# A change to a kernel

A Trainium2 kernel in raw Bass. Each change is traced through the code before it is run; then its result is given, and at the end why.

## The kernel

This version passes the check below. Parts that the changes do not touch are left out, as marked.

~~~python
from contextlib import ExitStack
import numpy as np
import concourse.bass as bass
from concourse import mybir
F32 = mybir.dt.float32
BF16 = mybir.dt.bfloat16
I32 = mybir.dt.int32
U8 = mybir.dt.uint8
ALU = mybir.AluOpType
ACT = mybir.ActivationFunctionType
AX_X = mybir.AxisListType.X
P = 128
B, S = 2, 1024
TOK = B * S
CH = 512
NCH = TOK // CH
H, HD = 16, 8
GH = 4
NG = H // GH
# ... lines 20 to 23 left out
NT0 = -(-CH // QT)
HID0, HID1 = 384, 512
NJ0, NJ1 = HID0 // P, HID1 // P
QSCALE = 1.0 / 127.0
DS, KW = 16, 4
# ... lines 29 to 35 stand in the diff
    return min(max(QT * t - WIN, 0), CH - P)
def win_queries(t):
    return QT * t, min(QT * (t + 1), CH)
def shape_constants():
    p = np.arange(P)
    f = np.float32
    same = lambda w: (p[:, None] // w == p[None, :] // w).astype(f)
    c = {}
    c["center"] = (np.eye(P) - 1.0 / P).astype(f)
    c["mean"] = np.full((P, P), 1.0 / P, f)
    rows = np.zeros((2, P, 2 * H), f)
    for n in range(2):
        rows[n, :, n * H:(n + 1) * H] = p[:, None] // HD == np.arange(H)[None, :]
# ... lines 49 to 55 left out
    for g in range(GH):
        for a in range(NG):
            pick[32 * g + HD, a, :, a, g] = 1
    c["pick"] = pick.reshape(P, NG * 32)
    c["ident"] = np.eye(P, dtype=f)
    c["headmask"] = (p[:, None] // HD == np.arange(H)[None, :]).astype(f)
    m = np.zeros((P, CH), f)
    for t in range(NT0):
        q0, q1 = win_queries(t)
        ok = np.abs(win_start(t) + p[:, None] - np.arange(q0, q1)[None, :]) <= WIN
        m[:, q0:q1][ok] = 1
    c["window"] = m
    oh = np.zeros((P, DS // 4, 32), f)
# ... lines 69 to 74 stand in the diff
    i = p[:, None].astype(np.float64)
    strip = np.ones((P, 2 * S - P), f)
    strip[:, S - P:S] = np.exp(-2 * LAMBDA * np.maximum(p[None, :] - i, 0))
    c["strip"] = strip
    c["fixT"] = np.tile(np.exp(-2 * LAMBDA * np.maximum(i - p[None, :], 0)), (1, GH)).astype(f)
    return c
def build(nc, W, out, last_stage=8):
    ctx = ExitStack()
    with ctx:
        def sb(name, shape, dt=F32):
            return ctx.enter_context(nc.sbuf_tensor(name, shape, dt))
        sems = {}
        def sem(name):
            if name not in sems:
                sems[name] = ctx.enter_context(nc.semaphore(name))
            return sems[name]
        PS = ctx.enter_context(nc.psum_tensor("PS", [P, 8, CH], F32))
        XP = sb("XP", [P, TOK])
        XR = sb("XR", [P, TOK])
        XN = sb("XN", [P, TOK])
        SQ = sb("SQ", [P, NCH, CH])
# ... lines 96 to 101 left out
        def load(name, width, dt=F32):
            if name in early_at:
                t = arena[:, early_at[name]:early_at[name] + 4 * width].bitcast(dt)
            else:
                t = sb("w_" + name, [P, width], dt)
            loads.append((t, name))
            return t
        center, mean, ident = load("center", P), load("mean", P), load("ident", P)
# ... lines 110 to 120 left out
        winb, bin_ = load("winb", 2 * P), load("binb", 2)
        wsT, bs_ = load("wsT", P), load("bs", 1)
        woT, bo_ = load("woT", P), load("bob", 1)
        N_EARLY = len(loads)
        w1T, w2T = load("w1T", HID1), load("w2T", HID1)
        h1T, h2T = load("h1T", NJ1 * HID1), load("h2T", NJ1 * HID1)
        w3T = load("w3T", HID1)
        scl = load("scl", 4 * NJ1 + 1)
        wqkv1, wlow = load("wqkv1", 3 * P), load("wlow", 3 * P)
        wo1 = load("wo1", NG * P)
        fixT = load("fixT", GH * P)
        minT = load("minT", 6 * P)
# ... lines 133 to 139 stand in the diff
        def place(free, dt=F32, at=None):
            size = int(np.prod(free)) * (2 if dt == BF16 else 4)
            if at is None:
                at = arena_at[0]
                arena_at[0] += size
            assert at + size <= ARENA, (at, size)
            v = arena[:, at:at + size].bitcast(dt)
            if len(free) == 2:
                v = v.rearrange("p (a b) -> p a b", a=free[0])
            if len(free) == 3:
                v = v.rearrange("p (a b c) -> p a b c", a=free[0], b=free[1])
            if len(free) == 4:
                v = v.rearrange("p (a b c d) -> p a b c d", a=free[0], b=free[1], c=free[2])
            return v
# ... lines 154 to 159 left out
        x_ready = sem("x_ready")
        eps_col = sb("eps_col", [P, 1])
        x_in, w_first, w_a0, w_in, w_late = (sem(n) for n in ("x_in", "w_first", "w_a0", "w_in", "w_late"))
        consts_ready, ffn0_ready = sem("consts_ready"), sem("ffn0_ready")
        load_parts = ((w_first, 0, N_FIRST), (w_a0, N_FIRST, N_A0), (w_in, N_A0, N_EARLY), (w_late, N_EARLY, len(loads)))
        def wait_loads(eng, part):
            s, n0, n1 = load_parts[part]
            eng.wait_ge(s, 16 * (n1 - n0))
        def apart(eng):
            eng.sem_inc(passed[eng.engine], 1)
# ... lines 170 to 174 left out
        ln_moved, ln_inverse, ln_spread = sem("ln_moved"), sem("ln_inverse"), sem("ln_spread")
# ... lines 176 to 184 left out
        def ln_pe(t, k, stage, src=None):
            src = src if src is not None else XP if stage < 2 else XR
# ... lines 187 to 200 left out
            for c, bank in enumerate(LN_BANKS[k]):
                t.wait_ge(ln_inverse, 2 * k + c // 2 + 1)
                for w in range(NW):
                    at = ln_at(bank) + w
                    mm = spread_column(t, PS[:, bank, w * P:(w + 1) * P], VAR[:, 1, c // 2, at:at + 1])
                mm.then_inc(ln_spread, 1)
        def ln_act(a, k, dst=None):
# ... lines 208 to 217 left out
        def ln_dve(v, k, dst=None, affine=None):
            dst = XN if dst is None else dst
# ... lines 220 to 248 left out
        def spread_sums_pe(t, bank, a, rsum, done):
            for w in range(NW):
                for g in range(GH):
                    row = 32 * w + GH * a + g
                    mm = t.matmul(PS[32 * g:32 * g + 32, bank, w * P:(w + 1) * P],
                                  ident[:, row:row + 1].broadcast_to((P, 32)), rsum, start=True, stop=True,
                                  skip_group_check=True)
# ... lines 256 to 273 left out
        SBANK = [0, 1, 6, 7]
        def a0_prep_pe(t):
            for c in range(NCH + 1):
                if c < NCH:
# ... lines 278 to 285 left out
                    for w in range(NT0):
                        k0 = c * CH + win_start(w)
                        mm = t.matmul(PS[:, 2 + w // 4, (w % 4) * P:(w % 4 + 1) * P], XN[:, k0:k0 + P],
                                      qkvT[:, 2 * P:3 * P], start=(w % 4 == 0), stop=(w % 4 == 3 or w == NT0 - 1),
                                      skip_group_check=True)
                    mm.then_inc(a0_v, 1)
                if c > 0:
# ... lines 293 to 295 left out
                    for n in range(2):
                        for w in range(NW):
                            at = (2 * w + n) * P
# ... lines 299 to 301 left out
                if c < NCH:
# ... lines 303 to 307 left out
                    for n, sq in enumerate((QS, KS)):
                        for w in range(NW):
                            mm = t.matmul(PS[32 * w:32 * w + 32, 4 + c % 2, 0:P], normrows[:, 32 * n:32 * n + 32],
                                          sq[:, w * P:(w + 1) * P], start=(n == 0), stop=(n == 1),
                                          skip_group_check=True)
# ... lines 313 to 373 left out
        def a0_heads_pe(t, i, j):
# ... lines 375 to 377 left out
            for hp in range(10):
                if hp < 8:
                    t.wait_ge(a0_s_free, c * 8 + hp + 1)
                    for h in (2 * hp, 2 * hp + 1):
                        bank = SBANK[h % 4]
                        t.wait_ge(a0_kz, c * H + h + 1)
                        for w in range(NT0):
                            q0, q1 = win_queries(w)
# ... lines 386 to 388 left out
                if hp >= 2:
# ... lines 390 to 395 left out
                    for w in range(NT0):
                        q0, q1 = win_queries(w)
                        for h in (2 * pr, 2 * pr + 1):
                            g = h % GH
                            mm = t.matmul(PS[32 * g:32 * g + 32, 2 + (h // GH) % 2, q0:q1], VW[j][:, w, h, :],
                                          E0[:, pr % 4, h % 2, q0:q1], start=(w == 0), stop=(w == NT0 - 1),
                                          skip_group_check=True)
# ... lines 403 to 430 left out
        def a0_dve(v):
# ... lines 432 to 447 left out
            def norm_o(c, j, a):
                v.wait_ge(a0_bc, c * NG + a + 1)
                bank = A0_SPREAD[j][a % len(A0_SPREAD[j])]
# ... lines 451 to 520 left out
        def f0_dve(v, use, natural):
# ... lines 522 to 527 left out
            def down(c, j):
                v.wait_ge(f0_y, NCH * use + c + 1)
                if natural:
                    dst = XR[:, bass.ds((c - j) * CH, S)].rearrange("p (a two) -> p a two", two=2)[:, :, j]
# ... lines 532 to 650 left out
        def f1_dve(v, use):
            with v.Fori(0, NCH // 2) as i:
                for j in range(2):
                    for b in range(NJ1):
                        m = NJ1 * NCH * use + NJ1 * (i * 2 + j) + b
                        v.wait_ge(f1_silu, m + 1)
                        v.scalar_tensor_tensor(out=F1_H[0][:, j, b, :], in0=PS[:, 2 + b % 2, :],
                                               scalar=scl[:, S_W2 + b:S_W2 + b + 1], in1=F1_SG[:, b % 2, :],
                                               op0=ALU.mult, op1=ALU.mult).then_inc(f1_h_free, 1)
                for j in range(2):
                    c = i * 2 + j
                    v.wait_ge(f1_y, NCH * use + c + 1)
                    v.scalar_tensor_tensor(out=XR[:, chunk(c)], in0=PS[:, 4 * j, :], scalar=scl[:, S_W3:S_W3 + 1],
                                           in1=XR[:, chunk(c)], op0=ALU.mult, op1=ALU.add).then_inc(x_ready, 1)
# ... lines 665 to 674 stand in the diff
        SPL = pt_at[1][:, 0:4 * 3 * CH].rearrange("p (v k s) -> p v k s", v=4, k=3), pt_at[0]
# ... lines 676 to 684 stand in the diff
        mscr = nc.dram_tensor("mscr", (NGRP * 2, GH, S), BF16).ap()
        a1_qkv, a1_kv, a1_lat, a1_latc, a1_kr = sem("a1_qkv"), sem("a1_kv"), sem("a1_lat"), sem("a1_latc"), sem("a1_kr")
# ... lines 687 to 711 stand in the diff
                x = XN[:, c * CH:(c + 1) * CH]
                t.wait_ge(ln_free, ln_count(4, c))
                if c > 0:
                    t.wait_ge(a1_ver, 4 * c - 2)
                t.matmul(PS[:, 0, :], wqkv1[:, 0:P], x, start=True, stop=True)
# ... lines 717 to 721 left out
                t.wait_ge(ln_free, ln_count(4, NCH - 1))
                t.wait_ge(a1_v, c + 1)
                t.matmul(PS[:, 3, :], wlow[:, P:2 * P], LAT, start=True, stop=True)
                for w in range(CH // P):
                    mm = t.matmul(PS[:, 4, w * P:(w + 1) * P], LAT[:, w * P:(w + 1) * P], wlow[:, 2 * P:3 * P],
# ... lines 727 to 732 stand in the diff
            def take_latent(c):
                a.wait_ge(a1_lat, c + 1)
                nc.scalar.copy(LAT, PS[:, 2, :]).then_inc(a1_latc, 1)
            def split(c):
                if c > 1:
                    a.wait_ge(a1_stored[c % 2], 64)
                for v in range(4):
                    a.wait_ge(a1_ver, 4 * c + v + 1)
                    nc.scalar.copy(SPL[c % 2][:, v, 0, :], V32[c % 2][:, v, :]).then_inc(a1_hi, 1)
# ... lines 742 to 744 left out
                for v in range(4):
                    a.wait_ge(a1_r1, 4 * c + v + 1)
                    nc.scalar.copy(SPL[c % 2][:, v, 1, :], V32[c % 2][:, v, :]).then_inc(a1_mid, 1)
# ... lines 748 to 751 left out
        def a1_prep_dve(v):
            v.wait_ge(a1_tab, 48)
            with v.Fori(0, B) as b:
                for j in range(2):
                    c = b * 2 + j
                    v.wait_ge(a1_qkv, c + 1)
                    for n, tab in ((0, FALL), (1, RISE), (2, RISE), (3, FALL)):
                        v.wait_ge(a1_lo_free, 4 * c + n + 1)
                        if n == 2:
                            v.wait_ge(a1_kr, c + 1)
                        v.scalar_tensor_tensor(out=V32[j][:, n, :], in0=PS[:, 0 if n < 2 else 3, :],
                                               scalar=SCALE if n < 2 else 1.0, in1=tab[:, j * CH:(j + 1) * CH],
                                               op0=ALU.mult, op1=ALU.mult).then_inc(a1_ver, 1)
                    v.tensor_copy(XN[:, chunk(c)], PS[:, 4, :]).then_inc(a1_v, 1)
# ... lines 766 to 781 stand in the diff
                nc.gpsimd.memset(VG[:, sl, :, :, HD:HD + 1], 1.0).then_inc(a1_vg0, 1)
            g.wait_ge(a1_vg0, 3)
        def a1_prep_pool(g):
            g.wait_ge(ln_inverse, 2 * 5)
            with g.Fori(0, NCH // 2) as i:
                for j in range(2):
                    for v in range(4):
                        g.wait_ge(a1_mid, 4 * (i * 2 + j) + v + 1)
                        nc.gpsimd.tensor_tensor(SPL[j][:, v, 2, :], V32[j][:, v, :], SPL[j][:, v, 1, :],
                                                ALU.subtract).then_inc(a1_lo_free, 1)
        def a1_pool(g):
# ... lines 793 to 895 stand in the diff
            return ON[:, c // 2 * NG + a, c % 2 * CH:(c % 2 + 1) * CH]
        def project_pe(t, c, st):
            if st == 0:
                sums_pe(t, A1_SUM[c // 2], lambda a: output(c, a), a1_sum)
            if 1 <= st <= NG:
                a = st - 1
                t.wait_ge(a1_rs, c + 1)
                banks = A1_SPREAD[c // 2]
                t.wait_ge(a1_inv, 2 + NG * c + a + 1 - len(banks))
                spread_sums_pe(t, banks[a % len(banks)], a, RSUM[:, 0, :], a1_bc)
            if 2 <= st <= NG + 1:
                a = st - 2
                if a == 0:
                    t.wait_ge(x_ready, 1 + NCH * 4 + c)
                t.wait_ge(a1_inv, 2 + NG * c + a + 1)
                mm = t.matmul(PS[:, A1_OUT[c // 2], :], wo1[:, a * P:(a + 1) * P], output(c, a), start=(a == 0), stop=(a == NG - 1))
                if a == NG - 1:
                    mm.then_inc(a1_y, 1)
        def project_dve(v, c, st):
            if st == 1:
                v.wait_ge(a1_sum, c + 1)
                v.reciprocal(RSUM[:, 0, :], PS[:, A1_SUM[c // 2], 0:P]).then_inc(a1_rs, 1)
            if 1 <= st <= NG:
                a = st - 1
                v.wait_ge(a1_bc, NG * c + a + 1)
                v.tensor_tensor(output(c, a), output(c, a), PS[:, A1_SPREAD[c // 2][a % len(A1_SPREAD[c // 2])], :], ALU.mult).then_inc(a1_inv, 1)
            if st == NG + 2:
# ... lines 923 to 1025 stand in the diff
        def a1_sp(sp):
            sp.wait_ge(x_ready, 1 + NCH * 4)
            for dst, name in ((STRIP, "strip"), (FALL, "fall"), (RISE, "rise")):
                sp.dma_start(dst, W[name]).then_inc(a1_tab, 16)
            def stores(c):
                b, j = c // 2, c % 2
                for v in range(4):
# ... lines 1033 to 1079 stand in the diff
        XA, DT, DU, SZ, YY = place([TOK]), place([TOK]), place([TOK]), place([TOK]), place([TOK])
        SG, SS = place([TOK]), place([TOK])
        CV = place([2, CH])
        HP_ = place([2, CH])
        BCP = place([3, TOK], BF16)
        BR = place([CH])
        DA, DBX, HH = place([4, CH]), place([2, CH]), place([4, CH])
        HC_ = place([4, CH])
        HL = place([DS])
        AN = place([DS])
        STT_, MV, GS = place([B, 2 * 6]), place([B, 2]), place([B, 8])
        m_norm = (HN, (mvec[:, 0:1], mvec[:, 1:2]))
        V_CW, V_CB, V_GG, V_GB, V_D, V_A = 2, 2 + KW, 3 + KW, 4 + KW, 5 + KW, 6 + KW
        m_p, m_x, m_z, m_abs, m_sg, m_gate = (sem(f"m_{x}") for x in ("p", "x", "z", "abs", "sg", "gate"))
        m_conv, m_silu, m_exp, m_ln, m_dt = (sem(f"m_{x}") for x in ("conv", "silu", "exp", "ln", "dt"))
        m_du, m_bc, m_an, m_done, m_pad = (sem(f"m_{x}") for x in ("du", "bc", "an", "done", "pad"))
        m_hp, m_ys = sem("m_hp"), sem("m_ys")
        m_bb, m_cb, m_da, m_dbx, m_st, m_hc = (sem("m_bb"), sem("m_cb"), sem("m_da"), sem("m_dbx"), sem("m_st"), sem("m_hc"))
        m_hl, m_sy, m_y, m_gn, m_gt, m_gd, m_yn, m_out, m_tmp = (sem(f"m_{x}") for x in (
# ... lines 1099 to 1110 left out
        def m_prep_act(a):
            a.wait_ge(m_pad, 1)
            for c in range(NCH):
                b, j = c // 2, c % 2
                at = slice(c * CH, (c + 1) * CH)
# ... lines 1116 to 1138 left out
        def m_prep_dve(v):
            v.memset(XC[:, :, 0:KW - 1], 0.0).then_inc(m_pad, 1)
            for c in range(NCH):
                b, j = c // 2, c % 2
                at = slice(c * CH, (c + 1) * CH)
# ... lines 1144 to 1164 left out
            for c in range(NCH):
                at = slice(c * CH, (c + 1) * CH)
# ... lines 1167 to 1270 left out
        def m_tail_dve(v):
# ... lines 1272 to 1282 left out
            for b in range(B):
# ... lines 1284 to 1298 left out
                for j in range(2):
                    c = 2 * b + j
                    v.tensor_scalar(YY[:, chunk(c)], YY[:, chunk(c)], g[:, 6:7], g[:, 7:8], ALU.mult,
                                    ALU.subtract).then_inc(m_tmp, 1)
                    v.wait_ge(m_tmp, c + 1)
                    v.tensor_tensor(YY[:, chunk(c)], YY[:, chunk(c)], SZ[:, chunk(c)], ALU.mult).then_inc(m_yn, 1)
            for c in range(NCH):
                v.wait_ge(m_out, c + 1)
                v.tensor_tensor(CV[:, c % 2, :], PS[:, c % 4, :], XN[:, chunk(c)], ALU.add).then_inc(m_tmp, 1)
                v.wait_ge(m_tmp, NCH + c + 1)
                v.tensor_tensor(XR[:, chunk(c)], XR[:, chunk(c)], CV[:, c % 2, :], ALU.add).then_inc(x_ready, 1)
# ... lines 1310 to 1326 left out
        def m_act(a):
            m_prep_act(a)
            m_scan_act(a)
            m_tail_act(a)
        def m_dve(v):
# ... lines 1332 to 1339 stand in the diff
        @block.sync
        def _(sp):
            sp.dma_start(XP[:], W["xT"]).then_inc(x_in, 16)
            for done, n0, n1 in load_parts:
                for t, name in loads[n0:n1]:
                    sp.dma_start(t if name in early_at else t[:], W[name]).then_inc(done, 16)
            if last_stage > 4:
                a1_sp(sp)
            sp.wait_ge(x_ready, 1 + NCH * last_stage)
            sp.dma_start(out, (XR if last_stage > 1 else XP)[:]).then_inc(out_done, 16)
            sp.wait_ge(out_done, 16)
        @block.tensor
        def _(t):
# ... lines 1353 to 1383 left out
        def _(a):
# ... lines 1385 to 1413 left out
        def _(v):
# ... lines 1415 to 1453 left out
        def _(g):
            g.wait_ge(consts_ready, 3)
            for k in range((1, 1, 2, 3, 4, 5, 6, 8, 9)[last_stage]):
                ln_pool(g, k)
                if k == 0:
# ... lines 1459 to 1467 stand in the diff
                if k == 7:
                    g.wait_ge(ln_inverse, 2 * 8)
                    m_scan_pool(g)
                    g.wait_ge(m_hp, 2 + NCH * NPAIR)
def pad_heads(w):
    n = w.shape[1]
    r = np.zeros((P, NG, n), w.dtype)
    for h in range(H):
        r[32 * (h % GH):32 * (h % GH) + HD, h // GH] = w[h * HD:(h + 1) * HD]
    return r.reshape(P, NG * n)
def kernel(**inputs):
# ... lines 1479 to 1493 left out
    rows = lambda a: a.T.reshape(NJ1, P, -1).transpose(1, 0, 2).reshape(P, -1)
# ... lines 1495 to 1526 left out
~~~

## The check

Each version is built for the chip and then run in the instruction-level simulator with its race detector on. The run must end, and the outputs must be finite and agree with the reference within bounds. A version can fail by a data race, a semaphore race, a deadlock, NaN or inf, wrong values, a read of memory that it has not written, or a refusal by the build. The simulator fills memory that was never written with NaN and refuses most reads of bytes that still belong to an earlier tile.

## Change 1, to the kernel above

~~~diff
--- before.py
+++ after.py
@@ -29,7 +29,7 @@
 NKT = S // P
 LAMBDA = 0.01
 KP = 48
-MROW = 96
+MROWS = 2
 NGRP = B * NG
 NEG = -1.0e30
 def win_start(t):
@@ -69,6 +69,10 @@
     for i in range(DS // 4):
         oh[:, i, i] = 1.0 / P
     c["statecol"] = oh.reshape(P, -1)
+    neg = np.zeros((P, P), f)
+    for half in range(2):
+        neg[64 * half + KP:64 * half + KP + MROWS] = -1
+    c["negrow"] = neg
     t = np.arange(S, dtype=np.float64) - S // 2
     c["fall"] = np.tile(np.exp(-LAMBDA * t), (P, 1)).astype(f)
     c["rise"] = np.tile(np.exp(LAMBDA * t), (P, 1)).astype(f)
@@ -133,7 +137,8 @@
         mout = load("mout", 2 * P)
         mvec = load("mvec", 2 + KW + 1 + 2 + 1 + DS)
         groupmean, statecol = load("groupmean", P), load("statecol", (DS // 4) * 32)
-        identb = sb("identb", [P, P], BF16)
+        negrow = load("negrow", P)
+        identb, negb = sb("identb", [P, P], BF16), sb("negb", [P, P], BF16)
         ffn0 = sb("ffn0", [P, 3 * HID0])
         tiny = sb("tiny", [P, 32])
         arena_at = [0]
@@ -665,10 +670,10 @@
         arena_at[0] = 0
         ON = place([NGRP, S])
         assert arena_at[0] == PK_AT
-        PK = place([2, GH, 4, S], BF16)
+        NSLOT = 4
+        PK = place([NSLOT, 2, 4, S], BF16)
         VG = place([2, NKT, GH, 32])
         PT = place([2, GH, CH])
-        PD = place([2, GH * P])
         arena_at[0] = 0
         V32 = SQ, place([4, CH])
         pt_at = (place([4, 3, CH], BF16), PT.rearrange("p a g s -> p (a g s)").bitcast(BF16))
@@ -676,9 +681,9 @@
         KV, LAT = place([CH]), place([CH])
         FALL, RISE = place([S]), place([S])
         STRIP = XP[:, 0:2 * S - P]
-        JUNK = SQ[:, 2:4, :].rearrange("p a b -> p (a b)").bitcast(BF16).rearrange("p (a b) -> p a b", a=4)
-        MX = SQ[:, 0, 0:P]
-        MH = SQ[:, 1, 0:P].bitcast(BF16).rearrange("p (k q) -> p k q", k=2)
+        JUNK = SQ[:, 2:4, :].rearrange("p a b -> p (a b)").bitcast(BF16).rearrange("p (a b) -> p a b", a=2)
+        MX = SQ[:, 0, 0:2 * P].rearrange("p (a b) -> p a b", a=2)
+        MH = SQ[:, 1, 0:2 * P].bitcast(BF16).rearrange("p (a k q) -> p a k q", a=2, k=2)
         VT = XN[:].rearrange("p (t a g d) -> p t a g d", t=TOK // P, a=NG, g=GH)
         scr = nc.dram_tensor("scr", (2, 3, B, P, 2, S), BF16).ap()
         scr_heads = scr.rearrange("s k b (a g d) v t -> s k (b a) g d (v t)", a=NG, g=GH)
@@ -687,25 +692,34 @@
         a1_ver, a1_hi, a1_r1, a1_mid, a1_lo_free = sem("a1_ver"), sem("a1_hi"), sem("a1_r1"), sem("a1_mid"), sem("a1_lo_free")
         a1_v, a1_tab, a1_zero = sem("a1_v"), sem("a1_tab"), sem("a1_zero")
         a1_stored = sem("a1_stored_even"), sem("a1_stored_odd")
-        pk_in = [[sem(f"pk_in{sl}{g}") for g in range(GH)] for sl in range(2)]
+        pk_in = [[sem(f"pk_in{sl}{g}") for g in range(GH)] for sl in range(NSLOT)]
         pk_m, p1_s, p1_free = sem("pk_m"), sem("p1_s"), sem("p1_free")
         m_c, m_t, m_h, m_l, m_w = sem("m_c"), sem("m_t"), sem("m_h"), sem("m_l"), sem("m_w")
         dg_s, dg_fix, dg_m, dg_free = sem("dg_s"), sem("dg_fix"), sem("dg_m"), sem("dg_free")
+        dg_even, a1_neg = sem("dg_even"), sem("a1_neg")
         s_s, s_free, pv_free, o_free, vg_in = sem("s_s"), sem("s_free"), sem("pv_free"), sem("o_free"), sem("vg_in")
         a1_bc, a1_inv, a1_y, a1_vg0 = sem("a1_bc"), sem("a1_inv"), sem("a1_y"), sem("a1_vg0")
         a1_sum, a1_rs = sem("a1_sum"), sem("a1_rs")
         SCALE = 1.0 / float(np.sqrt(P))
         NT1 = GH * NKT
-        S_BANKS, P1_BANKS = (0, 1, 4), (5, 6, 7)
         NS = 2 * NKT
-        PV0 = NS + 2
-        P10 = 2 + 2 * NT1 * NGRP
-        DG_PER = NKT
         PACKS = 6
-        def is_diag(s):
-            return s < NS and s % NKT // (NKT // 2) == s // NKT
-        def diag_index(s):
-            return sum(is_diag(r) for r in range(s))
+        NSTEP, NUNIT = NGRP * NS, NGRP * NT1
+        LEAD = NT1 + 8
+        S_BANKS, D_BANK, O_BANK, P1_PAIRS = (0, 1), 2, 3, (4, 6)
+        HEADS = (0, 2, 1, 3)
+        RING = [e for u in range(NUNIT) for e in
+                [("unit", u)] + ([("maxima", u // NT1 - 1)] if u % NT1 == 0 and u > 0 else [])] + [("maxima", NGRP - 1)]
+        RING_AT = {e: r for r, e in enumerate(RING)}
+        def row0(g):
+            return 64 * (g % 2)
+        def packed(n, g, v, cols, rows):
+            return PK[row0(g):row0(g) + rows, n % NSLOT, g // 2, v, cols]
+        def key_tile(s):
+            hf, i = divmod(s, NKT)
+            return NKT // 2 * (hf if i % 2 == 0 else 1 - hf) + i // 2
+        def is_diag(T):
+            return T % 2 == 0
         def a1_prep_pe(t):
             wait_loads(t, 3)
             for c in range(NCH):
@@ -727,6 +741,8 @@
                                   start=True, stop=True, skip_group_check=True)
                 mm.then_inc(a1_kr, 1)
         def a1_prep_act(a):
+            wait_loads(a, 3)
+            nc.scalar.copy(negb[:], negrow[:]).then_inc(a1_neg, 1)
             def take_kv(c):
                 a.wait_ge(a1_qkv, c + 1)
                 nc.scalar.copy(KV, PS[:, 1, :]).then_inc(a1_kv, 1)
@@ -766,16 +782,13 @@
                     for n in range(4):
                         v.wait_ge(a1_hi, 4 * c + n + 1)
                         v.tensor_tensor(V32[j][:, n, :], V32[j][:, n, :], SPL[j][:, n, 0, :], ALU.subtract).then_inc(a1_r1, 1)
-        def a1_zeros(g, r, norms):
-            if r == 32:
-                g.wait_ge(x_ready, 1 + NCH)
-            g.wait_ge(ln_inverse, 2 * norms)
-            nc.gpsimd.memset(PK[r:r + 32].rearrange("p a g v s -> p (a g v s)").bitcast(F32), 0.0).then_inc(a1_zero, 1)
-            g.wait_ge(a1_zero, r // 32)
+        def a1_minus_ones(g):
+            g.wait_ge(x_ready, 1 + NCH)
+            g.wait_ge(ln_inverse, 2 * 2)
+            for i, (r, side) in enumerate(((32, 2), (32, 3), (96, 2), (96, 3))):
+                nc.gpsimd.memset(PK[r:r + KP + MROWS - 32, :, :, side, :], -1.0).then_inc(a1_zero, 1)
+                g.wait_ge(a1_zero, i + 1)
         def a1_ones(g):
-            for sl in range(2):
-                nc.gpsimd.memset(PK[MROW:MROW + 2, sl, :, 2:4, :], -1.0).then_inc(a1_zero, 1)
-            g.wait_ge(a1_zero, 4)
             nc.gpsimd.memset(VG[:, :, :, :, :].rearrange("p a k g d -> p (a k g d)"), 0.0).then_inc(a1_vg0, 1)
             g.wait_ge(a1_vg0, 1)
             for sl in range(2):
@@ -793,103 +806,136 @@
             a1_prep_pool(g)
             g.wait_ge(a1_v, 1 + NCH)
             g.wait_ge(a1_vg0, 3)
-            with g.Fori(0, B) as b:
-                with g.Fori(0, NG // 2) as i:
-                    for sl in range(2):
-                        n = b * NG + i * 2 + sl
-                        g.wait_ge(pv_free, PV0 + NS * (n - 1))
-                        src = XN[:, bass.ds(b * S, S)].rearrange("p (t a w) -> p t a w", t=NKT, a=NG)
-                        src = src[:, :, bass.ds(i * 2 + sl, 1), :]
-                        src = src.rearrange("p t a (g d) -> p t (a g) d", g=GH)
-                        nc.gpsimd.tensor_copy(VG[:, sl, :, :, 0:HD], src).then_inc(vg_in, 1)
-        P1_FROM, P1_TO = 1, 14
-        def p1_tiles(s):
-            at = lambda k: min(max(k - P1_FROM, 0), P1_TO - P1_FROM) * NT1 // (P1_TO - P1_FROM)
-            return range(at(s), at(s + 1))
-        def p1_tile_pe(t, n, sl, tt, turn):
-            g, q = tt // NKT, tt % NKT
-            if q == 0:
-                t.wait_ge(pk_in[sl][g], 16 * PACKS * (turn + 1))
+            for n in range(NGRP):
+                b, a_ = divmod(n, NG)
+                if n >= 2:
+                    g.wait_ge(pv_free, NS * (n - 1))
+                src = VT[:, b * NKT:(b + 1) * NKT, a_, :, :]
+                nc.gpsimd.tensor_copy(VG[:, n % 2, :, :, 0:HD], src).then_inc(vg_in, 1)
+        def unit_of(u):
+            m, k = divmod(u, NT1)
+            return m, 2 * (k // 16) + 1 - k % 2, k % 16 // 2
+        def ring_wait(t, e):
+            r = RING_AT[e]
+            if r >= 2:
+                kind, i = RING[r - 2]
+                t.wait_ge(p1_free if kind == "unit" else m_l, i + 1)
+            return P1_PAIRS[r % 2]
+        def unit_pe(t, u, half):
+            m, g, q = unit_of(u)
+            bank = P1_PAIRS[RING_AT["unit", u] % 2] + half
+            if half == 0:
+                ring_wait(t, ("unit", u))
+                if q == 0:
+                    t.wait_ge(pk_in[m % NSLOT][g], 16 * PACKS * (m // NSLOT + 1))
             edge = P * (q + 1)
-            for half in range(2):
-                k = 2 * tt + half
-                t.wait_ge(p1_free, P10 - 2 + 2 * NT1 * n + max(k, 2))
-                bank = P1_BANKS[k % 3]
-                lo, hi = half * CH, (half + 1) * CH
-                for v, k0, k1 in ((0, lo, min(hi, edge)), (1, max(lo, edge), hi)):
-                    if k0 < k1:
-                        mm = t.matmul(PS[:, bank, k0 - lo:k1 - lo], PK[0:MROW, sl, g, v, q * P:(q + 1) * P],
-                                      PK[0:MROW, sl, g, 2 + v, k0:k1], start=True, stop=True, skip_group_check=True)
+            lo, hi = half * CH, (half + 1) * CH
+            for v, k0, k1 in ((0, lo, min(hi, edge)), (1, max(lo, edge), hi)):
+                if k0 < k1:
+                    mm = t.matmul(PS[:, bank, k0 - lo:k1 - lo], packed(m, g, v, slice(q * P, (q + 1) * P), KP),
+                                  packed(m, g, 2 + v, slice(k0, k1), KP), start=True, stop=True, skip_group_check=True)
+            if half == 1:
                 mm.then_inc(p1_s, 1)
-        def p1_tile_dve(v, n, tt):
-            q = tt % NKT
-            for half in range(2):
-                k = 2 * tt + half
-                v.wait_ge(p1_s, 2 * NT1 * n + k + 1)
-                apart(v)
-                at = S - P - q * P + half * CH
-                v.tensor_tensor_reduce(JUNK[:, k % 3, :], PS[:, P1_BANKS[k % 3], :], STRIP[:, at:at + CH], 1.0, -3.0e38,
-                                       ALU.mult, ALU.max, MX[:, half * NT1 + tt:half * NT1 + tt + 1]).then_inc(p1_free, 1)
-        def maxima_pe(t, n):
-            t.wait_ge(m_c, n + 1)
-            t.transpose(PS[:, P1_BANKS[0], 0:P], MX, ident[:]).then_inc(m_t, 1)
-        def maxima_dve(v, n):
-            v.wait_ge(p1_free, P10 + 2 * NT1 * (n + 1))
-            v.tensor_tensor(MX[:, 0:NT1], MX[:, 0:NT1], MX[:, NT1:2 * NT1], ALU.max).then_inc(m_c, 1)
-            v.wait_ge(m_t, n + 1)
-            v.tensor_copy(MH[0:NT1, 0, :], PS[0:NT1, P1_BANKS[0], 0:P]).then_inc(m_h, 1)
-            v.wait_ge(m_h, n + 1)
-            v.tensor_tensor(MH[0:NT1, 1, :], PS[0:NT1, P1_BANKS[0], 0:P], MH[0:NT1, 0, :], ALU.subtract).then_inc(m_l, 1)
-        def segments(s):
-            hf, kt = s // NKT, s % NKT
-            q0, q1 = hf * CH, (hf + 1) * CH
-            d0, d1 = kt * P, (kt + 1) * P
-            out_, at = [], 0
-            for v, a_, b_ in ((1, q0, min(q1, d0)), (0, max(q0, d1), q1)):
-                if a_ < b_:
-                    out_.append((v, at, a_, b_))
-                    at += b_ - a_
-            return out_, at
-        def diag_pe(t, n, sl, s):
-            kt = s % NKT
-            t.wait_ge(dg_free, DG_PER * n + diag_index(s) + 1)
-            for g in range(GH):
-                mm = t.matmul(PS[:, 2, g * P:(g + 1) * P], PK[0:MROW, sl, g, 2, kt * P:(kt + 1) * P],
-                              PK[0:MROW, sl, g, 0, kt * P:(kt + 1) * P], start=(g == 0), stop=False,
-                              skip_group_check=True)
-            mm.then_inc(dg_s, 1)
-        def diag_max_pe(t, n, sl, s):
-            kt = s % NKT
-            t.wait_ge(dg_fix, DG_PER * n + diag_index(s) + 1)
-            for g in range(GH):
-                mm = t.matmul(PS[:, 2, g * P:(g + 1) * P], PK[MROW:MROW + 2, sl, g, 2, kt * P:(kt + 1) * P],
-                              PK[MROW:MROW + 2, sl, g, 0, kt * P:(kt + 1) * P], start=False, stop=True,
-                              skip_group_check=True)
-            mm.then_inc(dg_m, 1)
-        def scores_pe(t, n, sl, s, g):
-            kt = s % NKT
-            k = GH * s + g
-            t.wait_ge(s_free, NS * GH * n + max(k, 2))
-            for v, at, a_, b_ in segments(s)[0]:
-                mm = t.matmul(PS[:, S_BANKS[k % 3], at:at + b_ - a_], PK[0:MROW + 2, sl, g, 2 + v, kt * P:(kt + 1) * P],
-                              PK[0:MROW + 2, sl, g, v, a_:b_], start=True, stop=True, skip_group_check=True)
+        def unit_dve(v, u):
+            m, g, q = unit_of(u)
+            bank = P1_PAIRS[RING_AT["unit", u] % 2]
+            v.wait_ge(p1_s, u + 1)
+            at = S - P - q * P
+            v.tensor_tensor_reduce(JUNK[:, u % 2, :], PS[:, bank:bank + 2, :].rearrange("p a b -> p (a b)"),
+                                   STRIP[:, at:at + S], 1.0, -3.0e38, ALU.mult, ALU.max,
+                                   MX[:, m % 2, g * NKT + q:g * NKT + q + 1]).then_inc(p1_free, 1)
+        def maxima_pe(t, m):
+            bank = ring_wait(t, ("maxima", m))
+            t.wait_ge(p1_free, NT1 * (m + 1))
+            t.transpose(PS[:, bank, 0:P], MX[:, m % 2, :], ident[:]).then_inc(m_t, 1)
+        def maxima_dve(v, m):
+            bank = P1_PAIRS[RING_AT["maxima", m] % 2]
+            if m >= 2:
+                v.wait_ge(m_w, 32 * (m - 1))
+            v.wait_ge(m_t, m + 1)
+            v.tensor_copy(MH[0:NT1, m % 2, 0, :], PS[0:NT1, bank, 0:P]).then_inc(m_h, 1)
+            v.wait_ge(m_h, m + 1)
+            v.tensor_tensor(MH[0:NT1, m % 2, 1, :], PS[0:NT1, bank, 0:P], MH[0:NT1, m % 2, 0, :],
+                            ALU.subtract).then_inc(m_l, 1)
+        def maxima_after(u):
+            r = RING_AT["unit", u] + 1
+            return RING[r][1] if RING[r][0] == "maxima" else None
+        def layout(T):
+            hf, kt = T % NS // NKT, key_tile(T % NS)
+            if not is_diag(T):
+                return ((1 if hf * CH < kt * P else 0, 0, 0, CH),), (0, CH), None, ((0, CH, 0),)
+            r = kt % 4
+            return (
+                (((0, P, P, CH),), (P, CH), 0, ((0, CH, 0),)),
+                (((0, 0, 2 * P, CH), (1, 2 * P, 0, P)), (0, 3 * P), 3 * P, ((0, 2 * P, 2 * P), (2 * P, CH, 0))),
+                (((0, P, 3 * P, CH), (1, 2 * P, 0, 2 * P)), (P, CH), 0, ((0, 2 * P, 2 * P), (2 * P, CH, 0))),
+                (((1, 0, 0, 3 * P),), (0, 3 * P), 3 * P, ((0, CH, 0),)),
+            )[r]
+        def diag_pe(t, T, heads):
+            n, kt, d = T // NS, key_tile(T % NS), T // 2
+            cols = slice(kt * P, (kt + 1) * P)
+            if heads[0] == HEADS[0]:
+                if d > 0:
+                    t.wait_ge(dg_free, d)
+            else:
+                t.wait_ge(dg_even, 2 * d + 1)
+            for g in heads:
+                mm = t.matmul(PS[:, D_BANK, g * P:(g + 1) * P], packed(n, g, 2, cols, KP), packed(n, g, 0, cols, KP),
+                              start=(g == 0), stop=False, skip_group_check=True)
+            mm.then_inc(dg_even if heads[0] == HEADS[0] else dg_s, 1)
+        def diag_max_pe(t, T, heads):
+            n, kt, d = T // NS, key_tile(T % NS), T // 2
+            cols = slice(kt * P, (kt + 1) * P)
+            if heads[0] == HEADS[0]:
+                t.wait_ge(dg_fix, d + 1)
+            else:
+                t.wait_ge(dg_even, 2 * d + 2)
+            for g in heads:
+                mm = t.matmul(PS[:, D_BANK, g * P:(g + 1) * P], negb[row0(g):row0(g) + KP + MROWS, :],
+                              packed(n, g, 0, cols, KP + MROWS), start=False, stop=True, skip_group_check=True)
+            mm.then_inc(dg_even if heads[0] == HEADS[0] else dg_m, 1)
+        def scores_pe(t, T, i):
+            n, s = divmod(T, NS)
+            kt, hf, g, e = key_tile(s), s // NKT, HEADS[i], GH * T + i
+            if e >= 2:
+                t.wait_ge(s_free, e - 1)
+            for v, at, a_, b_ in layout(T)[0]:
+                mm = t.matmul(PS[:, S_BANKS[e % 2], at:at + b_ - a_],
+                              packed(n, g, 2 + v, slice(kt * P, (kt + 1) * P), KP + MROWS),
+                              packed(n, g, v, slice(hf * CH + a_, hf * CH + b_), KP + MROWS),
+                              start=True, stop=True, skip_group_check=True)
             mm.then_inc(s_s, 1)
-        def pv_pe(t, n, sl, s):
-            hf, kt = s // NKT, s % NKT
-            t.wait_ge(s_free, 2 + NS * GH * n + GH * (s + 1))
-            if is_diag(s):
-                t.wait_ge(dg_free, 1 + DG_PER * n + diag_index(s) + 1)
-            if kt == 0:
-                t.wait_ge(o_free, 2 * n + hf + 1)
-            for g in range(GH):
-                vg = VG[:, sl, kt, g, :]
-                parts = [(PT[:, s % 2, g, at:at + b_ - a_], a_, b_) for _, at, a_, b_ in segments(s)[0]]
-                if is_diag(s):
-                    parts.append((PD[:, diag_index(s) % 2, g * P:(g + 1) * P], kt * P, (kt + 1) * P))
-                for m, (rhs, a_, b_) in enumerate(parts):
-                    mm = t.matmul(PS[32 * g:32 * g + 32, 3, a_ - hf * CH:b_ - hf * CH], vg, rhs,
-                                  start=(kt == 0 and m == 0), stop=(kt == NKT - 1), skip_group_check=True)
+        def pv_pe(t, T):
+            n, s = divmod(T, NS)
+            hf, kt = s // NKT, key_tile(s)
+            t.wait_ge(s_free, GH * (T + 1))
+            if is_diag(T):
+                t.wait_ge(dg_free, T // 2 + 1)
+            if s % NKT == 0 and T > 0:
+                t.wait_ge(o_free, 2 * n + hf)
+            for m, (a_, b_, q) in enumerate(layout(T)[3]):
+                for g in range(GH):
+                    mm = t.matmul(PS[32 * g:32 * g + 32, O_BANK, q:q + b_ - a_], VG[:, n % 2, kt, g, :],
+                                  PT[:, T % 2, g, a_:b_], start=(s % NKT == 0 and m == 0), stop=(s % NKT == NKT - 1),
+                                  skip_group_check=True)
             mm.then_inc(pv_free, 1)
+        def exp_act(a, T, i):
+            e = GH * T + i
+            a0_, a1_ = layout(T)[1]
+            a.wait_ge(s_s, e + 1)
+            nc.scalar.activation(PT[:, T % 2, HEADS[i], a0_:a1_], PS[:, S_BANKS[e % 2], a0_:a1_], ACT.Exp
+                                 ).then_inc(s_free, 1)
+        def diag_exp_act(a, T):
+            at = layout(T)[2]
+            a.wait_ge(dg_m, T // 2 + 1)
+            nc.scalar.activation(PT[:, T % 2, :, at:at + P], PS[:, D_BANK, :].rearrange("p (g q) -> p g q", g=GH),
+                                 ACT.Exp).then_inc(dg_free, 1)
+        def half_out(a, n, hf):
+            a.wait_ge(pv_free, NS * n + NKT * (hf + 1))
+            nc.scalar.copy(ON[:, n, hf * CH:(hf + 1) * CH], PS[:, O_BANK, :]).then_inc(o_free, 1)
+        def fix_dve(v, T):
+            v.wait_ge(dg_s, T // 2 + 1)
+            v.tensor_tensor(PS[:, D_BANK, :], PS[:, D_BANK, :], fixT[:], ALU.mult).then_inc(dg_fix, 1)
         PROJ_STEPS = NG + 3
         A1_SUM, A1_SPREAD, A1_OUT = (7, 0), ((5,), (1, 2)), (6, 3)
         def output(c, a):
@@ -923,103 +969,95 @@
                 v.wait_ge(a1_y, c + 1)
                 x = XR[:, c * CH:(c + 1) * CH]
                 v.tensor_tensor(x, PS[:, A1_OUT[c // 2], :], x, ALU.add).then_inc(x_ready, 1)
-        def group_pe(t, n, sl, turn, last=False):
-            t.wait_ge(pk_m, 32 * (n + 1))
-            t.wait_ge(vg_in, n + 1)
-            diag_max_pe(t, n, sl, 0)
-            for s in range(NS):
-                tiles = [] if last else list(p1_tiles(s))
-                def p1():
-                    if tiles:
-                        p1_tile_pe(t, n + 1, 1 - sl, tiles.pop(0), turn + sl)
-                scores_pe(t, n, sl, s, 0)
-                scores_pe(t, n, sl, s, 1)
-                scores_pe(t, n, sl, s, 2)
-                if is_diag(s + 1):
-                    diag_pe(t, n, sl, s + 1)
-                p1()
-                scores_pe(t, n, sl, s, 3)
-                if len(tiles) > 1:
-                    p1()
-                if s == P1_TO and not last:
-                    maxima_pe(t, n + 1)
-                if s == NS - 1 and not last:
-                    diag_pe(t, n + 1, 1 - sl, 0)
-                if s > 0:
-                    pv_pe(t, n, sl, s - 1)
-                if last and s < 2 * PROJ_STEPS:
-                    if s == 0:
-                        t.wait_ge(o_free, 1 + 2 * NG)
-                    project_pe(t, s // PROJ_STEPS, s % PROJ_STEPS)
-                p1()
-                if is_diag(s + 1):
-                    diag_max_pe(t, n, sl, s + 1)
-            pv_pe(t, n, sl, NS - 1)
-        def group_act(a, n):
-            for s in range(NS):
-                a.wait_ge(pv_free, PV0 + NS * n + s - 1)
-                if is_diag(s):
-                    a.wait_ge(dg_m, DG_PER * n + diag_index(s) + 1)
-                    nc.scalar.activation(PD[:, diag_index(s) % 2, :], PS[:, 2, :], ACT.Exp).then_inc(dg_free, 1)
-                w = segments(s)[1]
-                for g in range(GH):
-                    a.wait_ge(s_s, NS * GH * n + GH * s + g + 1)
-                    nc.scalar.activation(PT[:, s % 2, g, 0:w], PS[:, S_BANKS[(GH * s + g) % 3], 0:w], ACT.Exp).then_inc(s_free, 1)
-                if s == NKT:
-                    half_out(a, n, 0)
-            half_out(a, n, 1)
-        def half_out(a, n, hf):
-            a.wait_ge(pv_free, PV0 + NS * n + NKT * (hf + 1))
-            apart(a)
-            nc.scalar.copy(ON[:, bass.ds(n, 1), hf * CH:(hf + 1) * CH], PS[:, 3:4, :]).then_inc(o_free, 1)
-        def fix_dve(v, n, s):
-            v.wait_ge(dg_s, DG_PER * n + diag_index(s) + 1)
-            v.tensor_tensor(PS[:, 2, :], PS[:, 2, :], fixT[:], ALU.mult).then_inc(dg_fix, 1)
-        def group_dve(v, n, last=False):
-            for s in range(NS):
-                if is_diag(s + 1):
-                    fix_dve(v, n, s + 1)
-                if last and s < 2 * PROJ_STEPS:
-                    project_dve(v, s // PROJ_STEPS, s % PROJ_STEPS)
-                if not last:
-                    for tt in p1_tiles(s):
-                        p1_tile_dve(v, n + 1, tt)
-                    if s == P1_TO:
-                        maxima_dve(v, n + 1)
-            if not last:
-                fix_dve(v, n + 1, 0)
+        PROJ_FROM = (NUNIT - LEAD) // 2
         def a1_pe(t):
             a1_prep_pe(t)
             t.wait_ge(a1_v, 1 + NCH)
-            for tt in range(NT1):
-                p1_tile_pe(t, 0, 0, tt, 0)
-            diag_pe(t, 0, 0, 0)
-            maxima_pe(t, 0)
-            with t.Fori(0, NGRP // 2 - 1) as i:
-                group_pe(t, i * 2, 0, i)
-                group_pe(t, i * 2 + 1, 1, i)
-            group_pe(t, NGRP - 2, 0, NGRP // 2 - 1)
-            group_pe(t, NGRP - 1, 1, NGRP // 2 - 1, last=True)
-            t.wait_ge(o_free, 1 + 2 * NGRP)
+            for u in range(LEAD):
+                unit_pe(t, u, 0)
+                unit_pe(t, u, 1)
+                if maxima_after(u) is not None:
+                    diag_pe(t, 0, HEADS[0:2])
+                    maxima_pe(t, maxima_after(u))
+                    diag_pe(t, 0, HEADS[2:4])
+            t.wait_ge(a1_neg, 1)
+            for T in range(NSTEP):
+                n, s = divmod(T, NS)
+                u = LEAD + 2 * T
+                if s == 0:
+                    t.wait_ge(pk_m, 64 * (n + 1))
+                    t.wait_ge(vg_in, n + 1)
+                scores_pe(t, T, 0)
+                if u < NUNIT:
+                    unit_pe(t, u, 0)
+                scores_pe(t, T, 1)
+                if u < NUNIT:
+                    unit_pe(t, u, 1)
+                    if maxima_after(u) is not None:
+                        maxima_pe(t, maxima_after(u))
+                scores_pe(t, T, 2)
+                if u < NUNIT:
+                    unit_pe(t, u + 1, 0)
+                scores_pe(t, T, 3)
+                if u < NUNIT:
+                    unit_pe(t, u + 1, 1)
+                    if maxima_after(u + 1) is not None:
+                        maxima_pe(t, maxima_after(u + 1))
+                for heads in (HEADS[0:2], HEADS[2:4]):
+                    if is_diag(T):
+                        diag_max_pe(t, T, heads)
+                    elif T + 1 < NSTEP:
+                        diag_pe(t, T + 1, heads)
+                    if heads[0] == HEADS[0] and T > 0:
+                        pv_pe(t, T - 1)
+                if T >= PROJ_FROM and T - PROJ_FROM < 2 * PROJ_STEPS:
+                    if T == PROJ_FROM:
+                        t.wait_ge(p1_free, NUNIT)
+                        t.wait_ge(m_l, NGRP)
+                        t.wait_ge(o_free, 2 * NG)
+                    project_pe(t, *divmod(T - PROJ_FROM, PROJ_STEPS))
+            pv_pe(t, NSTEP - 1)
+            t.wait_ge(o_free, 2 * NGRP)
             for c in range(NCH // 2, NCH):
                 for st in range(PROJ_STEPS):
                     project_pe(t, c, st)
         def a1_act(a):
             a1_prep_act(a)
-            with a.Fori(0, NGRP) as n:
-                group_act(a, n)
+            for T in range(NSTEP):
+                n, s = divmod(T, NS)
+                if T >= 2:
+                    a.wait_ge(pv_free, T - 1)
+                exp_act(a, T, 0)
+                exp_act(a, T, 1)
+                if s == NKT + 1:
+                    half_out(a, n, 0)
+                if s == 1 and n > 0:
+                    half_out(a, n - 1, 1)
+                if T > 0 and is_diag(T - 1):
+                    diag_exp_act(a, T - 1)
+                exp_act(a, T, 2)
+                exp_act(a, T, 3)
+            half_out(a, NGRP - 1, 1)
         def a1_dve(v):
             a1_prep_dve(v)
             v.wait_ge(a1_lo_free, 8 + 4 * (NCH - 1))
-            v.memset(MX, 0.0).then_inc(preload, 1)
+            v.memset(MX.rearrange("p a b -> p (a b)"), 0.0).then_inc(preload, 1)
             v.wait_ge(preload, 3)
-            for tt in range(NT1):
-                p1_tile_dve(v, 0, tt)
-            fix_dve(v, 0, 0)
-            maxima_dve(v, 0)
-            with v.Fori(0, NGRP - 1) as n:
-                group_dve(v, n)
-            group_dve(v, NGRP - 1, last=True)
+            def unit_max(u):
+                unit_dve(v, u)
+                if maxima_after(u) is not None:
+                    maxima_dve(v, maxima_after(u))
+            for u in range(LEAD):
+                unit_max(u)
+            for T in range(NSTEP):
+                if is_diag(T):
+                    fix_dve(v, T)
+                u = LEAD + 2 * T
+                if u < NUNIT:
+                    unit_max(u)
+                    unit_max(u + 1)
+                if T >= PROJ_FROM and T - PROJ_FROM < 2 * PROJ_STEPS:
+                    project_dve(v, *divmod(T - PROJ_FROM, PROJ_STEPS))
             for c in range(NCH // 2, NCH):
                 for st in range(PROJ_STEPS):
                     project_dve(v, c, st)
@@ -1033,47 +1071,47 @@
                     sp.wait_ge(a1_lo_free, 8 + 4 * c + v + 1)
                     dst = scr[v // 2, :, b, :, v % 2, j * CH:(j + 1) * CH].rearrange("k p t -> p k t")
                     sp.dma_start(dst, SPL[c % 2][:, v, :, :]).then_inc(a1_stored[c % 2], 16)
-            def packs(n, sl, heads=range(GH)):
-                for g in heads:
+            def packs(n):
+                for g in (1, 0, 3, 2):
                     for side, orders in ((0, ((0, 3, 0), (1, 2, 3), (2, 1, 5))), (2, ((None, 3, 0), (None, 2, 3), (None, 1, 5)))):
                         for piece, reps, at in orders:
-                            rows = slice(at * HD, (at + reps) * HD)
-                            dst = PK[rows, sl, g, side:side + 2, :].rearrange("p v t -> p (v t)")
+                            rows = slice(row0(g) + at * HD, row0(g) + (at + reps) * HD)
+                            dst = PK[rows, n % NSLOT, g // 2, side:side + 2, :].rearrange("p v t -> p (v t)")
                             if piece is None:
-                                src = scr_heads[side // 2, 0:reps, bass.ds(n, 1), g].rearrange("k n d t -> (k n) d t")
+                                src = scr_heads[side // 2, 0:reps, n:n + 1, g].rearrange("k n d t -> (k n) d t")
                             else:
-                                src = scr_heads[side // 2, piece:piece + 1, bass.ds(n, 1), g].rearrange(
+                                src = scr_heads[side // 2, piece:piece + 1, n:n + 1, g].rearrange(
                                     "k n d t -> (k n) d t").broadcast_to((reps, HD, 2 * S))
-                            sp.dma_start(dst, src).then_inc(pk_in[sl][g], 16)
-            def maxima(n, sl):
+                            sp.dma_start(dst, src).then_inc(pk_in[n % NSLOT][g], 16)
+            def maxima(n):
                 sp.wait_ge(m_l, n + 1)
                 for k in range(2):
-                    sp.dma_start(mscr[bass.ds(n * 2 + k, 1)].rearrange("n g (t q) -> (n g t) q", q=P),
-                                 MH[0:NT1, k, :]).then_inc(m_w, 16)
+                    sp.dma_start(mscr[2 * n + k:2 * n + k + 1].rearrange("n g (t q) -> (n g t) q", q=P),
+                                 MH[0:NT1, n % 2, k, :]).then_inc(m_w, 16)
                 sp.wait_ge(m_w, 32 * (n + 1))
-                for v in range(2):
-                    sp.dma_start(PK[MROW:MROW + 2, sl, :, v, :], mscr[bass.ds(n * 2, 2)]).then_inc(pk_m, 16)
+                for half in range(2):
+                    src = mscr[2 * n:2 * n + 2].rearrange("k (sub half) t -> half k sub t", half=2)[half]
+                    for v in range(2):
+                        sp.dma_start(PK[64 * half + KP:64 * half + KP + MROWS, n % NSLOT, :, v, :], src).then_inc(pk_m, 16)
             stores(0)
             stores(1)
             sp.wait_ge(a1_stored[0], 64)
             sp.wait_ge(a1_stored[1], 64)
             sp.wait_ge(a1_zero, 4)
-            packs(0, 0, (0, 1))
+            packs(0)
             stores(2)
-            packs(0, 0, (2, 3))
+            packs(1)
             stores(3)
-            packs(1, 1)
+            packs(2)
             sp.wait_ge(a1_stored[0], 128)
             sp.wait_ge(a1_stored[1], 128)
-            maxima(0, 0)
-            with sp.Fori(0, NGRP // 2 - 1) as i:
-                maxima(i * 2 + 1, 1)
-                sp.wait_ge(pv_free, PV0 + NS * (i * 2 + 1))
-                packs(i * 2 + 2, 0)
-                maxima(i * 2 + 2, 0)
-                sp.wait_ge(pv_free, PV0 + NS * (i * 2 + 2))
-                packs(i * 2 + 3, 1)
-            maxima(NGRP - 1, 1)
+            maxima(0)
+            packs(3)
+            for n in range(1, NGRP):
+                maxima(n)
+                if n + 3 < NGRP:
+                    sp.wait_ge(pv_free, NS * n)
+                    packs(n + 3)
         arena_at[0] = 0
         HN = place([TOK])
         XC = place([B, KW - 1 + S])
@@ -1332,8 +1370,7 @@
             m_prep_dve(v)
             m_scan_dve(v)
             m_tail_dve(v)
-        PRELOADS = ((a1_lo_free, 8), (a1_v, 1), (p1_free, P10), (dg_free, 1), (s_free, 2), (pv_free, PV0),
-                    (o_free, 1), (a1_inv, 2), (m_done, 1), (m_dbx, 2), (m_hc, 2), (m_st, 4), (m_sy, 4), (m_y, 4), (m_hp, 2), (m_ys, 2))
+        PRELOADS = ((a1_lo_free, 8), (a1_v, 1), (a1_inv, 2), (m_done, 1), (m_dbx, 2), (m_hc, 2), (m_st, 4), (m_sy, 4), (m_y, 4), (m_hp, 2), (m_ys, 2))
         out_done = sem("out_done")
         preload = sem("preload")
         block = ctx.enter_context(nc.Block())
@@ -1459,9 +1496,9 @@
                     a0_pool(g)
                 if last_stage > 4:
                     if k == 1:
-                        a1_zeros(g, 32, 2)
+                        a1_minus_ones(g)
                     if k == 3:
-                        a1_zeros(g, 64, 4)
+                        g.wait_ge(ln_inverse, 2 * 4)
                         a1_ones(g)
                 if k == 4:
                     a1_pool(g)
~~~

### Trace

1. The hunks in order.
 - Constants: `MROW = 96` becomes `MROWS = 2`; the new constant `negrow` is -1 in rows 48-49 and 112-113.
 - Loads: `negrow`, and the bf16 tile `negb`.
 - Layout: `PK` becomes [4, 2, 4, S] with heads at partitions 0 and 64; `PD` is gone; `JUNK`, `MX` and `MH` are resized in `SQ`.
 - Semaphores: `pk_in` for 4 slots, new `dg_even` and `a1_neg`. Banks: scores 0,1; diagonal 2; output 3; unit pairs 4-5 and 6-7.
 - Pool: `a1_minus_ones` replaces `a1_zeros`; `a1_pool` is unrolled.
 - PE, Act, DVE and SP: group loops are unrolled, on PE, Act and DVE over T, on SP over n; preloads for the p1, dg, s, pv and o semaphores are dropped.

2. Space. Old `PK` is 2*4*4*1024*2 = 65536 bytes per partition; new is 4*2*4*1024*2 = 65536. `PD` frees 4096 bytes. `negrow` adds 512 and `negb` 256. `arena_at[0] == PK_AT` is unaffected, since `ON` is unchanged. Arena use falls, while named tiles grow by 768 bytes; the total cannot be formed.

3. `JUNK`: `SQ[:, 2:4, :]` is 1024 fp32, or 2048 bf16, split as [2, 1024]. The unit writes `JUNK[:, u % 2, :]` of 1024, matching the bank pair's 1024 and `STRIP[:, at:at+S]`. With q=0, at = 896 and the end is 1920 = 2*S-P; with q=7, at = 0. Both are inside. `MX` is 256 columns as [2,128]; `MH` is 256 fp32 = 512 bf16 as [2,2,128]. `V32[0]` is `SQ`, whose last readers are the Pool subtracts; DVE waits `a1_lo_free, 8 + 4 * (NCH - 1)` = 20. The count starts at 8 and ends at 24, so 20 means 12 subtracts are done, covering chunks 0 to 2. Chunk 2 uses `SQ`, chunk 3 uses `V32[1]`, which is placed elsewhere. This closes.

4. Does one instruction with two PSUM banks stand? `PS[:, bank:bank+2, :]` is contiguous 1024 fp32; the Trainium skill says a single instruction may read multiple PSUM banks. It is one PSUM input plus one SBUF input. Legal.

5. `a1_minus_ones`: rows 32 to 50 (`KP+MROWS-32` = 18) and 96 to 114, sides 2 and 3. Starts at 32 and 96 with 18 partitions. The bf16 4-D view has all slots. It raises `a1_zero` to 4, and SP waits `a1_zero, 4`, then packs overwrite rows up to 48. Piece layouts: at 0 with 3 reps, 3 with 2, 5 with 1, HD = 8: rows 0-23, 24-39, 40-47. All 48 rows filled on sides 0 and 2. Rows 48-49: sides 2,3 hold -1; sides 0,1 come from `maxima` of that group. The timing wait `x_ready, 1+NCH` at k == 1: the old code waited that for r == 32 with the same `ln_inverse, 2*2`. The memory now covers partitions 96-113, and earlier users of the arena bytes at `PK`'s offset matter. Old zeros: r=32 at norms 2, r=64 at norms 4; what covered MROW 96? `a1_ones` wrote 96-97 after k == 3. So old rows 64-97 waited for `ln_inverse` 8, while row 32-63 could be written after layer 0 attention. Why might rows 64 and 96 have needed the later point? That may be just spreading the work, or a user such as f0 or f1 placing data in the arena over `PK_AT`. Such users would use all partitions, so rows 32-63 would suffer as well. A user limited to partitions above 64 is implausible, though NJ and hidden tiles use P = 128. The early arena loads are all-partition too. This closes as far as printed lines go.

6. Does `a1_ones` keep its count? `a1_vg0` goes to 1, then 3 by two memsets. Pool waits 3. Fine. VG bytes: the old place had the same precondition `ln_inverse, 2 * 4`, retained inline.

7. Ring. RING places ("maxima", m-1) after unit u with u%32==0, u>0. So after unit 32 comes maxima 0. `ring_wait` for r needs entry r-2 consumed: unit by `p1_free`, i+1; maxima by `m_l`, i+1. `p1_free` is unit-ordered, `m_l` group-ordered. Unit 33 is at r=34, r-2 = 32 = unit 32: `p1_free >= 33`. Maxima 0 is at r=33, waits unit 31 (`p1_free` 32). Unit 34 at r=35 waits maxima 0. Bank index alternates by r%2. `maxima_pe` also waits `p1_free >= 32*(m+1)`. MX half m%2 is rewritten by unit 64, after DVE itself did `maxima_dve(0)` that waited `m_t`. The transpose is done. Good.

8. Deadlock around LEAD = 40. PE prologue: units 0..39, with maxima 0 after unit 32 surrounded by `diag_pe(0)`. `diag_pe(heads 2:4)` waits `dg_even >= 1`, set by the first pair. DVE: units in order, `maxima_dve(0)` after unit 32, then fix_dve(0). Last maxima: NUNIT = 256, NSTEP = 128; u = 40+2T < 256 for T < 108. `maxima_after(255)` is maxima 7, as the RING ends so. Are u and u+1 parities consistent? u is even, and m-1 after unit 32k, i.e. `maxima_after(u)`; both engines handle both. PROJ_FROM = 108.

9. `m_w` wait in `maxima_dve`: m >= 2, `m_w >= 32(m-1)`; SP `maxima(m-2)` makes 32*(m-1). Could SP be blocked? SP order: maxima(n), then `pv_free >= 16n`, packs(n+3). maxima(1) precedes `pv_free >= 16`. Group 2's units run from u=64, i.e. T=12, needing packs(2), issued in advance. maxima 2 is after unit 96 (T=28): needs `m_w` 32, done. Unit 128 (group 4, T=44) needs packs(4), which waits `pv_free >= 16`. Fine. Scores of group n at T=16n need `pk_m >= 64(n+1)`: maxima 1 comes after unit 64, T=12; scores of T=16 follow. No cycle. `maxima(n)` writes mscr, reads after `m_w`; partial counts: `m_w >= 32(n+1)` is total of all issued then. DVE's wait `32(m-1)` can only be met when earlier DMAs total; could DMA increments of maxima(m-1) fill? SP issues them only after waiting for `32(m-1)`. Clean.

10. `pk_m`: 4 DMAs of 16 per group, total 64. SP does not wait between groups: group n+1's could be issued before n's finish? `pk_m` group n+1 DMAs follow `m_l >= n+2`, from DVE, whose maxima n+1 follows unit 32(n+2). Maxima 1 is after unit 64, at T=12, and T=0 had PE wait `pk_m >= 64`, so PE passed that before T=12. Ordered. Slot reuse: pk_m rows of n+4 in slot n%4 are written after maxima(n+4) at T around 16(n+3)+12, SP having waited `pv_free >= 16(n+1)` before packs(n+4). Good; `pv_free` of T=16(n+1)-1 follows scores on PE in order, and matmul completion order is stated by the Trainium skill.

11. `pk_in[slot][g]` wait 96*(m//4+1): packs n and n+4 of a slot are apart by a PE read. Units of m wait before. Good. Does diag and score read imply all heads? Units for all heads ran.

12. The maxima source: `mscr[...].rearrange("k (sub half) t -> half k sub t")[half]` gives [2 k, 2 sub, 1024]; head g = 2*sub+half, at row0 = 64*(g%2), g//2. Matches. MX column g*8+q, transposed rows g*8+q: `(n g t) q`. Good. bf16 hi plus lo times -1.

13. Diagonal PSUM groups. Bank 2: `start=(g == 0)` with HEADS (0,2,1,3), g=0 first, and 2,1,3 overwrite as bits are cleared. K partitions at row 0 and 64: heads 0,2 use row tile 0 (48 rows), heads 1,3 row tile 64. `dg_even` separates the two row tiles in one bank: counts 2d+1, 2d+2. Does `diag_max_pe` second pair wait `2d+2`, set by the first pair? Yes. Between diag_pe second pair and diag_max first pair: `dg_fix`. Good. `negb[row0:row0+50]` against K rows 0..49: rows 0-47 zero, rows 48-49 -1. Side 0 data finite. Stationary zeros times finite values give 0.

14. Score banks: consecutive e alternate banks, so heads 0 and 2 (row 0), banks 0,1; then heads 1,3 in banks 0,1 after `s_free >= e-1`. Layout segments in one bank share a row tile. Units of head g are row tile g%2, alternating u gives g odd/even, each pair its own banks with ring wait. bank 4 and 5 halves. Unit K=48 at row 64. The output bank 3 has K = 128.

15. Layout for diagonals: r=1: out: scores P..? segments (0, at 0, 256..512), (1, 256, 0..128); exp 0..384; diag at 384. PV parts: PT 0..256 → q 256; PT 256..512 → q 0: columns 0..128 and diag at 128..256. Correct. r=2: at 128: queries 384-512; at 256: 0-256; diag at 0 → queries 256..384. PV: 0..256→256, 256..512→0. Correct. r=0 and r=3 likewise. Non-diagonal: variant 1 if hf*512 < kt*128, with key in other half. key_tile: hf=0, even i: i//2; odd: 4 + i//2. hf=1: even: 4+i//2. T even is diagonal. Good. PV `start` at m==0 for s first: r=0, full width. Different g use distinct quadrants. Good.

16. Act. `diag_exp_act(T-1)` at odd T after two exps of T; pv(T-1) on PE waits `dg_free`. PE at T: scores of all four, needing `s_free`; exp e=2,3 of T follow diag_exp(T-1), which needs `dg_m` of T-1 issued at step T-1. No cycle. scores(T,2) needs exp(T,0). `half_out(n-1,1)` at s==1 waits `pv_free >= 16n`: pv(16n-1) is issued in PE step T=16n, after scores T; Act at T=16n+1 after exps 0,1 of it. PE at 16n+1 scores 2,3 wait `s_free` for exp 0,1 already done, then pv(16n) waits `o_free >= 2n`. Progress. Pv wait counts: `o_free >= 2n+hf`, at T=8: 1. Good. PT slot: Act `pv_free >= T-1`. Good.

17. Projection mid: c=0,1 use banks sum 7, spread 5, out 6, free after units at `p1_free` 256, `m_l` 8. `o_free >= 8` covers groups 0-3 at T=108: half_out(3,1) at T=65. PE waits fine. Later c uses banks 0,1,2,3 after `o_free` 16. RSUM and `a1_inv` preload retained. Bank 0 and 1 scores finished by pv. Dead: DVE at T=108 order: fix_dve, project_dve, matching PE; `project_pe` waits `a1_inv`, DVE not blocked. `fix_dve` at T=110 needs `dg_s` from PE step 109, placed before project_pe(109). PE project(109) waits DVE project st 1's reciprocal `a1_rs`, DVE step 109, needing `a1_sum` from PE 108. Fine.

18. `unit_dve` dropped `apart(v)`; its purpose is not printed. Old MX merge is absent, `MX` zeroed once: columns 32-127 stay zero. Same-engine JUNK rewrites: u and u+2 write same bytes on one in-order engine with `p1_s` waits; u+2's PE wait on `p1_free >= u+1` (r-2) precedes `p1_s`, ordering the two. After maxima insertion: unit 34 waits `m_l` 1, which DVE issued after `p1_free` 33. JUNK of unit 32 ordered. `wait_ge(preload, 3)` relies on `preload` count: old same, and the PRELOADS list shrank. If `preload` counts only the two engine stages, unaffected.

19. Prologue bank safety: `unit_pe(0)` at r=0 uses banks 4,5 with no ring wait; PS bank 4 was last written by the prep kr matmuls, read by DVE `v.tensor_copy(XN, PS[:,4,:])` raising `a1_v`; PE waits `a1_v, 1+NCH`. Banks 0 and 3 were read by earlier DVE ops; bank 1 and 2 by Act's `take_kv`, `take_latent`, followed by lat results through DVE. Scores e=0 in bank 0: fine. `diag_pe` bank 2: LAT copied before `a1_latc`, used by PE. Units 6,7: unit 1 bank 6/7 last read in layer norm; normalisation was consumed before prep. V32[0]/MX ordering closed.

20. `negb` written by Act after load wait; `a1_neg` wait on PE. XN read by Pool after `a1_v`. VG slot wait `pv_free >= 16(n-1)`. All close. The riskiest new access is the second-row-tile write into bank 2, ordered by `dg_even`; the forecast is a pass, with the early memset of partitions 96-113 as the residual risk.

Verdict before the run: it passes the check (chance of passing: 77 in 100).

### Result

The version passed the check. It also gave the right result on a Trainium2 chip.

## Why change 1 passed

A near version failed with a data race:

~~~text
RaceCondition: Serialization hazard (Pool instruction with Q7 core 2 writing SBUF partitions 32-47 then Pool instruction with Q7 core 0 writing SBUF partitions 32-47): the earlier instruction is Pool instruction #13 and engine Pool is only synchronized with Pool instructions through #12 when the current instruction issues; two Q7 cores both reading, or both writing, the same 16 SBUF partitions at the same time can corrupt data and hang the Pool engine (seen on trn2 hardware). Make the Pool engine wait for the earlier instruction's completion before it issues the current one.
Earlier instruction:
[cut]
~~~

From that version to this one:

~~~diff
--- before.py
+++ after.py
@@ -785,7 +785,8 @@
         def a1_minus_ones(g):
             g.wait_ge(x_ready, 1 + NCH)
-            for r in (32, 96):
-                for side in (2, 3):
-                    nc.gpsimd.memset(PK[r:r + KP + MROWS - 32, :, :, side, :], -1.0).then_inc(a1_zero, 1)
+            g.wait_ge(ln_inverse, 2 * 2)
+            for i, (r, side) in enumerate(((32, 2), (32, 3), (96, 2), (96, 3))):
+                nc.gpsimd.memset(PK[r:r + KP + MROWS - 32, :, :, side, :], -1.0).then_inc(a1_zero, 1)
+                g.wait_ge(a1_zero, i + 1)
         def a1_ones(g):
             nc.gpsimd.memset(VG[:, :, :, :, :].rearrange("p a k g d -> p (a k g d)"), 0.0).then_inc(a1_vg0, 1)
~~~

The easiest place to break was `a1_minus_ones`. Its memsets start at partition 32 or 96 and cover 18 partitions. Q7 cores are counted from an operand's start, so core 0 writes 32-47 or 96-111. An instruction starting at partition 0 reaches those with core 2 or 6. Consecutive Pool instructions are no barrier between cores, as the Trainium skill's GPSIMD page states.

The near version waited only for `x_ready, 1 + NCH` and then issued the memsets. Its message reports core 2, then core 0, writing 32-47, with Pool synchronized only through #12 while #13 was the earlier writer. Instruction #13 is likely the last Pool work of `ln_pool` for norm 1; its body is left out.

The passing version adds `g.wait_ge(ln_inverse, 2 * 2)`, two counts for each of norms 0 and 1, which the removed `a1_zeros` also held. `g.wait_ge(a1_zero, i + 1)` orders each memset's completion, so later start-0 Pool work cannot overlap the last one. The rule is the message's: two cores both reading, or both writing, the same 16 partitions, whatever the bytes. A version with only one of the two added waits was not run.

The trace in hindsight. The forecast was right, but the trace did not reach the risk the near version exposes. Step 5 quoted `ln_inverse, 2*2` and `a1_zero`, yet tested only who owns the arena bytes, never which Q7 cores serve partitions 32-49 and 96-113. Step 20's residual risk pointed at the right function, but at its memsets of partitions 96-113, where the message reports 32-47, and for another reason.

The recounts hold: 1920 for the strip end, T < 108, `maxima` 2 at T=28, 96 per `pk_in` turn, `o_free` 8 from groups 0-3.

Steps 5, 18 and 19 rested partly on left-out lines: arena users, the purpose of `apart` and the `preload` count, and earlier users of the banks. The result settles those doubts for this version.

To carry over. When a change adds or moves a Pool compute instruction whose start partition differs from its Pool neighbours', count the Q7 cores from each operand's start.
